# A change to a kernel

A Trainium2 kernel in raw Bass. Each change is traced through the code before it is run; then its result is given, and at the end why.

## The inputs

From the reference program:

~~~python
kernel_name = 'mk_gnn_resnorm_d4_gnn_r32_8e0280'
~~~

The reference program's inputs, by name, type and shape:

~~~text
x: float32 [3125, 256]
src: int32 [53125]
dst: int32 [53125]
edge_attr_128: float32 [53125, 128]
edge_type_16: int32 [53125]
L0_gnn_W1: float32 [256, 128]
L0_gnn_a1: float32 [1, 256]
L0_gnn_W2: float32 [256, 128]
L0_gnn_a2: float32 [1, 256]
L1_gnn_relvectors: float32 [16, 256]
L1_gnn_w_ih: float32 [768, 256]
L1_gnn_w_hh: float32 [768, 256]
L1_gnn_b_ih: float32 [768]
L1_gnn_b_hh: float32 [768]
L2_gnn_W: float32 [256, 256]
L2_gnn_b: float32 [256]
L2_gnn_mag_w: float32 [1, 256]
L2_gnn_mag_b: float32 [1]
L2_gnn_attn_w: float32 [1, 512]
L3_gnn_Wq1: float32 [256, 256]
L3_gnn_bq1: float32 [256]
L3_gnn_Wk1: float32 [256, 256]
L3_gnn_bk1: float32 [256]
L3_gnn_Wv1: float32 [256, 256]
L3_gnn_bv1: float32 [256]
L3_gnn_We1: float32 [128, 256]
L3_gnn_be1: float32 [256]
L3_gnn_Ws1: float32 [256, 256]
L3_gnn_bs1: float32 [256]
L3_gnn_Wq2: float32 [256, 256]
L3_gnn_bq2: float32 [256]
L3_gnn_Wk2: float32 [256, 256]
L3_gnn_bk2: float32 [256]
L3_gnn_Wv2: float32 [256, 256]
L3_gnn_bv2: float32 [256]
L3_gnn_We2: float32 [128, 256]
L3_gnn_be2: float32 [256]
L3_gnn_Ws2: float32 [256, 256]
L3_gnn_bs2: float32 [256]
~~~

## The kernel

This version passes the check below. Parts that the changes do not touch are left out, as marked.

~~~python
from contextlib import ExitStack
import concourse.bass as bass
from concourse import mybir
F32 = mybir.dt.float32
I32 = mybir.dt.int32
BF16 = mybir.dt.bfloat16
ALU = mybir.AluOpType
ACT = mybir.ActivationFunctionType
AX = mybir.AxisListType.X
P = 128
N, F = 3125, 256
E = 53125
NT = -(-N // P)
NP = NT * P
GRP = 5
NG = NT // GRP
# ... lines 17 to 31 left out
NB = 16
# ... lines 33 to 35 left out
LHW = 260
KVW = 256 + LHW
# ... lines 38 to 50 left out
class Chain:
    def __init__(self, eng, sem):
        self.eng, self.sem, self.n = eng, sem, 0
    def __call__(self, ins):
        self.n += 1
        ins.then_inc(self.sem, 1)
        self.eng.wait_ge(self.sem, self.n)
def graph_layers(nc, a, out):
    ctx = ExitStack()
    with ctx:
# ... lines 61 to 67 left out
        def sem(name):
            phase_sems.append(nc.alloc_semaphore(name=name))
            return phase_sems[-1]
# ... lines 71 to 94 left out
        H = room[:, :, 0:F]
# ... lines 96 to 112 left out
        small = sb("small", [P, 3, 16, GRP])
# ... lines 114 to 129 left out
        def group(t, i):
            return t[:, i * GRP:(i + 1) * GRP, :]
# ... lines 132 to 145 left out
        X = held(first_layers, "X", [P, NT, F])
# ... lines 147 to 179 left out
        def start_up():
            ld_x = [sem(f"ld_x{i}") for i in range(NG)]
            names = ("ld_w ld_d ld_s padded consts pads less_ready counted summed row_ready row_spread wprod_ready w_ready packed pk_out starts_ready starts_out starts_in "
                     "tiles_in tables_ready t_ready t_taken lo_ready lo_out u_in u_ready u_out u_back xt_ready xt_taken h_ready h_taken dve pool")
            (ld_w, ld_d, ld_s, padded, consts, pads, less_ready, counted, summed, row_ready, row_spread, wprod_ready, w_ready, packed, pk_out, starts_ready, starts_out, starts_in,
             tiles_in, tables_ready, t_ready, t_taken, lo_ready, lo_out, u_in, u_ready, u_out, u_back, xt_ready, xt_taken, h_ready, h_taken, dv, pl) = [sem("up_" + n) for n in names.split()]
            h_out = [sem(f"up_h_out{u}") for u in range(2)]
            with ExitStack() as scope:
# ... lines 188 to 219 left out
                with nc.Block() as block:
                    @block.sync
                    def _(sp):
# ... lines 223 to 227 left out
                        for i in range(NG):
                            tiles = slice(i * GRP, min(NT - 1, (i + 1) * GRP))
                            sp.dma_start(X[:, tiles, :], a["x"][tiles.start * P:tiles.stop * P, :].rearrange("(t p) f -> p t f", p=P)).then_inc(ld_x[i], 16)
                        sp.dma_start(X[0:TAIL, NT - 1, :], a["x"][(NT - 1) * P:N, :]).then_inc(ld_x[NG - 1], 16)
# ... lines 232 to 277 left out
                    def _(dve):
                        step = Chain(dve, dv)
# ... lines 280 to 282 left out
                        nc.vector.memset(X[:, NT - 1, :], 0.0).then_inc(padded, 1)
# ... lines 284 to 291 left out
                        for q in range(4):
                            for m in range(6):
                                last = nc.vector.tensor_scalar(less[:, q, m, :], blk_b[:, :], float(q * 6 + m + 1), None, ALU.is_lt)
                            last.then_inc(less_ready, 1)
# ... lines 296 to 365 left out
                    def _(pe):
                        def transposes(t):
# ... lines 368 to 371 left out
                            for k in range(2):
                                mm = nc.tensor.transpose(PS[6 + t % 2][:, k * P:(k + 1) * P], X[:, t, k * P:(k + 1) * P], ident[:, :])
# ... lines 374 to 404 left out
                    def _(act):
# ... lines 406 to 414 left out
                        for n in range(2):
                            for lr in range(2):
                                act.wait_ge(wprod_ready, 2 * n + lr + 1)
                                c = F + n + (0 if lr else 2)
                                for half in range(2):
                                    part = wprod[:, 2 * n + lr, half, :]
                                    last = nc.scalar.activation(part, part, ACT.Copy, accum_out=w0[:, half, c:c + 1])
                        last.then_inc(w_ready, 1)
# ... lines 423 to 435 left out
        def moments(dve, step, rows, q):
            stats = small[:, q, 8:14, :].rearrange("p a n -> p (a n)").rearrange("p (n a) -> p n a", n=GRP)
            mv = small[:, q, 14:16, :].rearrange("p a n -> p (a n)").rearrange("p (n a) -> p n a", n=GRP)
            for n in range(GRP):
                last = nc.vector.bn_stats(stats[:, n, :], rows[:, n, :])
            step(last)
            for n in range(GRP):
                last = nc.vector.bn_aggr(mv[:, n, :], stats[:, n, :])
            step(last)
            return nc.vector.tensor_scalar(small[:, q, 1, :], mv[:, :, 1], 1.0e-5, None, ALU.add)
        def normalize(step, out_rows, rows, q):
            mv = small[:, q, 14:16, :].rearrange("p a n -> p (a n)").rearrange("p (n a) -> p n a", n=GRP)
            step(nc.vector.reciprocal(small[:, q, 3, :], small[:, q, 2, :]))
            for n in range(GRP):
                last = nc.vector.tensor_scalar(out_rows[:, n, :], rows[:, n, :], mv[:, n, 0:1], small[:, q, 3, n:n + 1], ALU.subtract, ALU.mult)
            return last
# ... lines 452 to 459 left out
        RA = 32
# ... lines 461 to 465 left out
        def aggregate0():
            names = "lo_in0 lo_in1 lo_in2 lo_in3 oht_ready oh_ready z_terms z_ready w_ready rows_ready products added dve act".split()
            lo_in0, lo_in1, lo_in2, lo_in3, oht_ready, oh_ready, z_terms, z_ready, w_ready, rows_ready, products, added, dv, ac = [
                sem("a0_" + n) for n in names]
            lo_in = (lo_in0, lo_in1, lo_in2, lo_in3)
            oht_out = [sem(f"a0_oht_out{u}") for u in range(3)]
            ends_in, d_in, c_ready, c_out, c_in, f_ready, f_out, f_in = [sem("seg_" + n) for n in "ends_in d_in c_ready c_out c_in f_ready f_out f_in".split()]
# ... lines 473 to 480 left out
            with ExitStack() as scope:
# ... lines 482 to 486 left out
                with nc.Block() as block:
# ... lines 488 to 495 left out
                    def _(sp):
                        def segments(part):
                            if part == 0:
# ... lines 499 to 503 left out
                            elif part == 1:
# ... lines 505 to 507 left out
                            elif part == 2:
# ... lines 509 to 512 left out
                            elif part == 3:
                                sp.wait_ge(f_ready, 1)
                                for n in range(2):
                                    sp.dma_start(f_tab[n, :].rearrange("(b i) -> i b", i=NB), all_c[n * R:n * R + NB, :], allow_slow_non_contiguous=True).then_inc(f_out, 16)
                            elif part == 4:
# ... lines 518 to 531 left out
                    def _(dve):
                        step = Chain(dve, dv)
# ... lines 534 to 569 left out
                        def penalties(b):
# ... lines 571 to 575 left out
                            for n in (b, b + 1):
                                last = nc.vector.tensor_tensor_scan(pen_row[:, n, :], nextB[:, n, :], dB[:, n, :], 0.0, ALU.mult, ALU.max)
                            step(last)
                            nc.vector.tensor_scalar(pen_row[:, some, :], pen_row[:, some, :], BIG, -BIG, ALU.mult, ALU.add)
                        def segments(part):
                            if part == 0:
# ... lines 582 to 588 left out
                            elif part == 1:
# ... lines 590 to 593 left out
                                dve.sem_inc(f_ready, 1)
                            elif part == 2:
                                dve.wait_ge(f_in, 32)
                                step(nc.vector.memset(pen_tile[:, :, :, :, :], -BIG))
                                for n in range(2):
                                    for h in range(H3):
                                        last = nc.vector.tensor_copy(pen_tile[:, n, :, h, 1 - n:NB + 1 - n], c0[:, n, :].rearrange("o (b i) -> o b i", i=NB))
                                step(last)
# ... lines 602 to 607 left out
                        for g in range(NH):
                            blocks = tile_ints(block_i, g * HB, HB, mybir.EngineType.DVE, NT - 1)
                            add_window(4 * g, blocks)
                            if g + 1 < NH:
                                one_hots(g + 1)
                            add_window(4 * g + 1, blocks)
                            if g + 1 < NH:
                                logits(g + 1)
                            if g + 3 < NH:
                                one_hots_of_places(g + 3)
                            add_window(4 * g + 2, blocks)
                            add_window(4 * g + 3, blocks)
                            if 13 <= g < 20:
                                same_node(4 * (g - 13))
                            if 23 <= g < 37:
                                penalties(2 * (g - 23))
# ... lines 624 to 629 stand in the diff
                            s0 = g * HB % RA
                            act.wait_ge(z_ready, g + 1)
                            nc.scalar.activation(grow[:, s0:s0 + HB, F:F + 2], z[:, g % 2, :, :], ACT.Exp, scale=-1.0).then_inc(w_ready, 1)
                            act.wait_ge(w_ready, g + 1)
                            for u in range(HB):
                                for h in range(2):
                                    part = grow[:, s0 + u, h * P:(h + 1) * P]
                                    last = nc.scalar.activation(part, part, ACT.Copy, scale=grow[:, s0 + u, F + h:F + h + 1])
                                last.then_inc(rows_ready, 1)
                    @block.tensor
                    def _(pe):
                        def terms(g):
                            blocks = tile_ints(block_i, g * HB, HB, mybir.EngineType.PE, NT - 1)
                            pe.wait_ge(oht_ready, g + 1)
                            if g >= 2:
                                pe.wait_ge(z_ready, g - 1)
# ... lines 646 to 657 left out
                        def second(r, turn):
                            t, n = 2 * r + 1, window_no(r) + 1
                            pe.wait_ge(rows_ready, t + 1)
                            rows_of, ones_of = grow[:, t % RA, :], oh[:, t // HB % 2, t % HB, :]
                            if last_of_batch(r):
                                pe.wait_ge(added, n - WINS + 1)
                                nc.tensor.matmul(own_window_of(0, r, F + 2), ones_of, rows_of, start=True, stop=True, skip_group_check=True).then_inc(products, 1)
                            else:
                                nc.tensor.matmul(window_by_turn(0, r, turn, F + 2), ones_of, rows_of, start=False, stop=True, skip_group_check=True).then_inc(products, 1)
                        terms(0)
                        terms(1)
                        for r in range(PAIRS):
                            if r % 4 == 0:
                                turn = turns(r, 4)
                            if r % PB == 0:
                                first(r)
                            if not last_of_batch(r):
                                first(r + 1)
                            second(r, turn[r % 4])
                            if r % 4 == 1 and r // 4 + 2 < NH:
# ... lines 678 to 685 stand in the diff
                whh_r = held(scope, "whh_r", [P, 6, F])
                w2_r = held(scope, "w2_r", [P, 2, F])
                atail = held(scope, "atail", [P, 2, ED])
                rows = held(scope, "rows_f0", [P, 3, GRP, F])
                low = held(scope, "low_f0", [P, 2, GRP, F])
                acc_zero, first_spread = sem("f0_acc_zero"), sem("f0_first_spread")
                with nc.Block() as block:
# ... lines 693 to 699 stand in the diff
                        step = Chain(dve, dv)
                        def shares(i):
                            q, r = i % 3, rows[:, i % 3, :, :]
                            den = small[:, q, 4:6, :].rearrange("p h n -> p n h")
                            rden = small[:, q, 6:8, :].rearrange("p h n -> p n h")
                            step(nc.vector.tensor_scalar(den, group(acc, i)[:, :, F:F + 2], 1.0e-38, None, ALU.max))
                            step(nc.vector.reciprocal(small[:, q, 6:8, :], small[:, q, 4:6, :]))
                            step(nc.vector.tensor_tensor(r.rearrange("p n (h c) -> p n h c", h=2), group(acc, i)[:, :, 0:F].rearrange("p n (h c) -> p n h c", h=2),
                                                         rden.unsqueeze(3).broadcast_to([P, GRP, 2, P]), ALU.mult))
# ... lines 709 to 721 stand in the diff
                                shares(i)
                            if 0 <= i - 1 < NG:
                                sums(i - 1)
                            if i >= 2:
                                norm(i - 2)
                            if i == 1:
                                dve.wait_ge(first_spread, 1)
                                nc.vector.tensor_scalar(not_first[:, :], PS[0][:, 0:NBT], iota_p[:, 0:1], None, ALU.not_equal)
                                dve.wait_ge(u_ready, 4)
                                by_tile = PS[6][:, 0:EU].rearrange("q (j p) -> q j p", j=J)
                                nc.vector.tensor_scalar(in_first[:, :].rearrange("q (p j) -> q j p", j=J), by_tile, iota_p[:, 0:1], None, ALU.is_le)
                                nc.vector.tensor_scalar(in_next[:, :].rearrange("q (p j) -> q j p", j=J), by_tile, iota_p[:, 0:1], None, ALU.is_gt)
                    @block.tensor
                    def _(pe):
                        nc.tensor.matmul(PS[0][:, 0:NBT], ones[0:1, :], first0[:, :], start=True, stop=True).then_inc(first_spread, 1)
                        for n in range(3):
# ... lines 738 to 751 left out
                                        mm = nc.tensor.transpose(PS[4 + n % 2][:, o * P:(o + 1) * P], rows_w[:, half * 3 + o, k * P:(k + 1) * P], ident[:, :])
                                    mm.then_inc(wt_ready, 1)
                                    n += 1
                        for k in range(2):
                            pe.wait_ge(wt_taken, n - 1)
                            for o in range(2):
                                mm = nc.tensor.transpose(PS[4 + n % 2][:, o * P:(o + 1) * P], w2_r[:, o, k * P:(k + 1) * P], ident[:, :])
                            mm.then_inc(wt_ready, 1)
                            n += 1
                    @block.scalar
                    def _(act):
                        def take_weights(n0, n1):
                            for n in range(n0, n1):
                                act.wait_ge(wt_ready, n + 1)
                                if n < 8:
                                    m, k, half = n // 4, n // 2 % 2, n % 2
                                    nc.scalar.copy(wbig[:, m, k, half * 384:(half + 1) * 384], PS[4 + n % 2][:, 0:384]).then_inc(wt_taken, 1)
                                else:
                                    nc.scalar.copy(w2T[:, n - 8, 0:F], PS[4 + n % 2][:, 0:F]).then_inc(wt_taken, 1)
                        for i in range(NG + 1):
                            if i < NG:
                                act.wait_ge(low_ready, i + 1)
                                nc.scalar.activation(low[:, i % 2, :, :], low[:, i % 2, :, :], ACT.Exp).then_inc(e_ready, 1)
                            if i >= 1:
# ... lines 776 to 781 stand in the diff
                                    nc.scalar.copy(table[:, :].rearrange("q (p j) -> q j p", j=J), PS[n + 1][:, 0:EU].rearrange("q (j p) -> q j p", j=J))
                            if 2 <= i < 5:
                                take_weights((i - 2) * 4, min(10, (i - 1) * 4))
                    @block.sync
                    def _(sp):
                        sp.dma_start(wih_r[:, :, :], a["L1_gnn_w_ih"].rearrange("(o p) k -> p o k", p=P)).then_inc(ld_w, 16)
                        sp.dma_start(whh_r[:, :, :], a["L1_gnn_w_hh"].rearrange("(o p) k -> p o k", p=P)).then_inc(ld_w, 16)
                        sp.dma_start(w2_r[:, :, :], a["L2_gnn_W"].rearrange("(o p) k -> p o k", p=P)).then_inc(ld_w, 16)
                        sp.dma_start(relr[:, :], a["L1_gnn_relvectors"]).then_inc(ld_w, 16)
                        for n in range(2):
                            sp.dma_start(bc_a2[:, n, :], a["L2_gnn_attn_w"][:, n * F:(n + 1) * F].broadcast_to([P, F])).then_inc(ld_x, 16)
                        sp.dma_start(bc_b2[:, 0:F], a["L2_gnn_b"].unsqueeze(0).broadcast_to([P, F])).then_inc(ld_x, 16)
                        sp.dma_start(bc_b2[:, F:F + 1], a["L2_gnn_mag_b"].unsqueeze(0).broadcast_to([P, 1])).then_inc(ld_x, 16)
                        for k in range(2):
                            sp.dma_start(w2T[:, k, F:F + 1], a["L2_gnn_mag_w"][0:1, k * P:(k + 1) * P].rearrange("a p -> p a"),
                                         allow_slow_non_contiguous=True).then_inc(ld_x, 16)
                        sp.dma_start(bc_t[:, :], a["L1_gnn_b_ih"].unsqueeze(0).broadcast_to([P, 768])).then_inc(ld_x, 16)
# ... lines 799 to 804 left out
                        for i in range(NG):
                            sp.wait_ge(x_ready, i + 1)
                            sp.dma_start(table_rows(x_tab, i), group(X, i)).then_inc(x_out, 16)
                        sp.wait_ge(tail_out, 32)
                        sp.wait_ge(ld_x, 16 * 8)
                        sp.wait_ge(x_out, NG * 16)
        def aggregate1():
            a_in = [sem(f"a1_a_in{u}") for u in range(3)]
            aT_out = [sem(f"a1_aT_out{u}") for u in range(3)]
            names = "oh_ready products added at_ready at_taken fix_in fix_out dve".split()
            oh_ready, products, added, at_ready, at_taken, fix_in, fix_out, dv = [sem("a1_" + n) for n in names]
            xt_ready, xt_taken, gh_ready, gh_taken = [sem("a1_" + n) for n in "xt_ready xt_taken gh_ready gh_taken".split()]
            gh_out = [sem(f"a1_gh_out{u}") for u in range(2)]
# ... lines 818 to 822 left out
            with ExitStack() as scope:
# ... lines 824 to 831 left out
                with nc.Block() as block:
# ... lines 833 to 868 left out
                    def _(dve):
# ... lines 870 to 898 left out
                        step = Chain(dve, dv)
# ... lines 900 to 928 left out
                    def _(pe):
# ... lines 930 to 937 left out
                        def hidden_transposes(n):
                            if n >= 1:
                                pe.wait_ge(gh_taken, n)
                            for k in range(2):
                                mm = nc.tensor.transpose(PS[5][:, F + k * P:F + (k + 1) * P], X[:, n, k * P:(k + 1) * P], ident[:, :])
# ... lines 943 to 972 left out
        def finish1():
            names = """c_ready c_taken xt_ready xt_taken mm_ready mm_taken sig_ready tanh_ask tanh_ready var_ready std_ready x_ready z_used t2_ready t2_taken
                       p2_ready p2_taken squared nrm_ready h_ready acc_zero dve act"""
            (c_ready, c_taken, xt_ready, xt_taken, mm_ready, mm_taken, sig_ready, tanh_ask, tanh_ready, var_ready, std_ready, x_ready, z_used, t2_ready, t2_taken,
             p2_ready, p2_taken, squared, nrm_ready, h_ready, acc_zero, dv, ac) = [sem("f1_" + n) for n in names.split()]
            gh_first, gh_rest, gh_n, h_out = [[sem(f"f1_{n}{u}") for u in range(2)] for n in ("gh_first", "gh_rest", "gh_n", "h_out")]
# ... lines 979 to 982 left out
            with ExitStack() as scope:
# ... lines 984 to 993 left out
                with nc.Block() as block:
                    @block.gpsimd
                    def _(pool):
                        for i in range(NG):
                            pool.wait_ge(xt_ready, (i + 1) * GRP)
                            nc.gpsimd.memset(group(acc, i), 0.0).then_inc(acc_zero, 1)
                    @block.sync
                    def _(sp):
# ... lines 1002 to 1008 left out
                        for i in range(NG + 2):
# ... lines 1010 to 1013 left out
                            if j >= 0:
                                sp.wait_ge(h_ready, j + 1)
                                sp.dma_start(table_rows(h2_tab, j)[:, :, 0:F], group(H, j)).then_inc(h_out[j % 2], 16)
# ... lines 1017 to 1020 left out
                    def _(pe):
# ... lines 1022 to 1045 left out
                        def turn(s):
                            if s == 0:
                                pe.wait_ge(c_taken, NC)
                            if s % GRP == 0:
                                pe.wait_ge(x_ready, s // GRP + 1)
                            if s >= 1:
                                pe.wait_ge(t2_taken, s)
                            for k in range(2):
                                mm = nc.tensor.transpose(PS[6][:, k * P:(k + 1) * P], X[:, s, k * P:(k + 1) * P], ident[:, :])
# ... lines 1055 to 1075 left out
                    def _(act):
# ... lines 1077 to 1097 left out
                        def magnitudes(j):
                            act.wait_ge(squared, (j + 1) * GRP)
                            nc.scalar.activation(small[:, j % 3, 5, :], ss[:, j % 2, :, 3], ACT.Sqrt)
                            nc.scalar.activation(small[:, j % 3, 4, :], ss[:, j % 2, :, 0], ACT.Sigmoid).then_inc(nrm_ready, 1)
# ... lines 1102 to 1104 left out
                        for k in range(STEPS1):
# ... lines 1106 to 1121 left out
                            if n == 3 and 0 <= i < NG:
                                act.wait_ge(var_ready, i + 1)
                                nc.scalar.activation(small[:, i % 3, 2, :], small[:, i % 3, 1, :], ACT.Sqrt).then_inc(std_ready, 1)
                    @block.vector
                    def _(dve):
                        step = Chain(dve, dv)
# ... lines 1128 to 1135 left out
                        def begin_gates(i):
                            r, _, n_i, n_h = (gates[:, i % 2, :, q * F:(q + 1) * F] for q in range(4))
                            if i >= 1:
                                dve.wait_ge(x_ready, i)
# ... lines 1140 to 1143 left out
                        def combine(i):
                            u, z = (gates[:, i % 2, :, q * F:(q + 1) * F] for q in range(2))
                            dve.wait_ge(tanh_ready, i + 1)
                            nc.vector.scalar_tensor_tensor(u, z, 1.0, group(X, i), ALU.add, ALU.mult)
# ... lines 1148 to 1150 left out
                            moments(dve, step, nn, i % 3).then_inc(var_ready, 1)
# ... lines 1152 to 1158 left out
                        def scale(j):
# ... lines 1160 to 1163 left out
                            step(nc.vector.tensor_scalar(small[:, q, 5, :], small[:, q, 5, :], 1.0e-12, None, ALU.max))
                            step(nc.vector.reciprocal(small[:, q, 6, :], small[:, q, 5, :]))
                            step(nc.vector.scalar_tensor_tensor(small[:, q, 7, :], small[:, q, 4, :], 1.5, small[:, q, 6, :], ALU.mult, ALU.mult))
                            factor = small[:, q, 7, :]
                            nc.vector.tensor_tensor(s_tab[:, tiles, 0:1], ss[:, j % 2, :, 2:3], factor.unsqueeze(2), ALU.mult)
                            nc.vector.tensor_tensor(lasts[:, j % 2, :, 1:2], ss[:, j % 2, :, 1:2], factor.unsqueeze(2), ALU.mult)
                            for n in range(GRP):
                                last = nc.vector.tensor_scalar(H[:, j * GRP + n, :], H[:, j * GRP + n, :], factor[:, n:n + 1], None, ALU.mult)
                            step(last)
                            dve.sem_inc(h_ready, 1)
                        step(nc.vector.memset(lasts[:, :, :, :], 1.0))
                        for k in range(STEPS1):
# ... lines 1176 to 1184 left out
                            if n == 3 and 0 <= i - 2 < NG:
                                scale(i - 2)
                            if n == 4 and 0 <= i < NG:
                                dve.wait_ge(std_ready, i + 1)
                                normalize(step, group(X, i), nn, i % 3).then_inc(x_ready, 1)
# ... lines 1190 to 1198 left out
        class RunningSoftmax:
            def __init__(self, scope, tag, heads, least):
                self.heads, self.least = heads, least
                names = "x_in tops_ready tops_in carries_ready carries_in fac_ready fac_exp max_ready max_in d_ready w_ready fm_in fm_taken rescaled"
                (self.x_in, self.tops_ready, self.tops_in, self.carries_ready, self.carries_in, self.fac_ready, self.fac_exp, self.max_ready, self.max_in,
                 self.d_ready, self.w_ready, self.fm_in, self.fm_taken, self.rescaled) = [sem(f"{tag}_{n}") for n in names.split()]
# ... lines 1205 to 1226 left out
            def pe(self, pe, b, part, scores_ready, count):
                if part == 0:
# ... lines 1229 to 1234 left out
                elif part == 1:
                    pe.wait_ge(self.tops_ready, b + 1)
                    nc.tensor.transpose(self.cells(self.tops[:, 1:2 * H3 * CELLS + 1])[:, :, 0:NB], self.run[:, P - 1:P], ident[:, :]).then_inc(self.tops_in, 1)
                elif part == 2:
                    pe.wait_ge(self.carries_ready, b + 1)
                    nc.tensor.transpose(self.car, self.into[:, :, :].rearrange("o h i -> o (h i)"), ident[0:1, 0:1]).then_inc(self.carries_in, 1)
                elif part == 3:
                    pe.wait_ge(self.max_ready, b + 1)
                    nc.tensor.transpose(self.max2, self.top[:, :], ident[:, :]).then_inc(self.max_in, 1)
                elif part == 5:
# ... lines 1245 to 1250 left out
            def dve(self, dve, step, b, part):
                heads, R = self.heads, H3 * NB
                if part == 0:
                    dve.wait_ge(self.x_in, b + 1)
                    nc.vector.tensor_tensor_scan(self.run[:, :], pen_next[:, b, :], self.x, -BIG, ALU.add, ALU.max).then_inc(self.tops_ready, 1)
                elif part == 1:
# ... lines 1257 to 1269 left out
                elif part == 2:
# ... lines 1271 to 1274 left out
                elif part == 3:
# ... lines 1276 to 1289 left out
        def aggregate2():
            names = "oht_in0 oht_in1 oht_in2 oh_ready terms_ready sums_done rows_ready products added zeroed dve".split()
            oht_in0, oht_in1, oht_in2, oh_ready, terms_ready, sums_done, rows_ready, products, added, zeroed, dv = [
                sem("a2_" + n) for n in names]
            oht_in = (oht_in0, oht_in1, oht_in2)
            with ExitStack() as scope:
# ... lines 1296 to 1302 left out
                with nc.Block() as block:
# ... lines 1304 to 1317 left out
                    def _(dve):
                        step = Chain(dve, dv)
# ... lines 1320 to 1332 left out
                        def rescale(c, block_of_first):
# ... lines 1334 to 1336 left out
                            part = acc[:, ds(block_of_first, 1), 0:F + 1].rearrange("p a c -> p (a c)")
                            nc.vector.tensor_tensor(part, part, sm.fm[:, :].broadcast_to([P, F + 1]), ALU.mult).then_inc(sm.rescaled, 1)
# ... lines 1339 to 1371 left out
                    def _(act):
                        for b in range(SLOTS):
# ... lines 1374 to 1376 left out
                            for j in range(8):
                                for t in range(c * NB + 2 * j, c * NB + 2 * j + 2):
                                    if 2 * j < weighed(c):
                                        row = grow[:, t % R2, 0:F + 1]
                                        nc.scalar.activation(row, row, ACT.Copy, scale=w[:, c % 2, t % NB:t % NB + 1]).then_inc(rows_ready, 1)
# ... lines 1382 to 1417 left out
        class Projection:
            def __init__(self, scope, layer, rows, onto):
                ln = str(layer)
                self.layer, self.rows, self.onto = ln, rows, onto
                names = "ld_w xt_ready xt_taken mm_ready mm_taken hi_ready mid_ready low_ready rest1_ready rest2_ready".split()
                (self.ld_w, self.xt_ready, self.xt_taken, self.mm_ready, self.mm_taken,
                 self.hi_ready, self.mid_ready, self.low_ready, self.rest1_ready, self.rest2_ready) = [sem(f"p3{ln}_{n}") for n in names]
                self.q = held(scope, f"q{ln}", [P, 2 * GRP, F])
                self.rest = held(scope, f"rest{ln}", [P, 4, F])
                self.out_done = [sem(f"p3{ln}_out{u}") for u in range(2)]
# ... lines 1428 to 1452 left out
            def turn(self, pe, t):
                if t >= 2:
                    pe.wait_ge(self.xt_taken, t - 1)
                for k in range(2):
                    mm = nc.tensor.transpose(PS[6 + t % 2][:, k * P:(k + 1) * P], self.rows[:, t, k * P:(k + 1) * P], ident[:, :])
# ... lines 1458 to 1474 left out
            def round_queries(self, act, t):
# ... lines 1476 to 1481 left out
                if 0 <= t - 2 < NT:
                    act.wait_ge(self.rest2_ready, t - 1)
                    nc.scalar.copy(Q3[:, t - 2, 2, :], self.rest[:, (t - 2) % 4, :]).then_inc(self.low_ready, 1)
            def query_rests(self, pool, t):
                if t < NT:
                    pool.wait_ge(self.hi_ready, t + 1)
                    if t >= 4:
                        pool.wait_ge(self.low_ready, t - 3)
# ... lines 1490 to 1516 left out
        def factors(step, q):
            mv = small[:, q, 14:16, :].rearrange("p a n -> p (a n)").rearrange("p (n a) -> p n a", n=GRP)
            step(nc.vector.reciprocal(small[:, q, 3, :], small[:, q, 2, :]))
            return nc.vector.scalar_tensor_tensor(small[:, q, 0, :], mv[:, :, 0], -1.0, small[:, q, 3, :], ALU.mult, ALU.mult)
        def finish2():
            early.close()
            h_ready, n_ready, t_ask, t_ready, var_ready, std_ready, f_ready, x_ready, x_out, dv, ac = [
                sem("f2_" + n) for n in "h_ready n_ready t_ask t_ready var_ready std_ready f_ready x_ready x_out dve act".split()]
            with ExitStack() as scope:
# ... lines 1526 to 1528 left out
                pr = Projection(scope, 1, X, None)
                acc_zero = sem("f2_acc_zero")
                with nc.Block() as block:
                    @block.gpsimd
                    def _(pool):
                        for i in range(NG):
                            pool.wait_ge(h_ready, i + 1)
                            nc.gpsimd.memset(group(acc, i), 0.0).then_inc(acc_zero, 1)
# ... lines 1537 to 1542 left out
                    def _(dve):
                        step = Chain(dve, dv)
                        def combine(i):
                            q, r = i % 3, hc[:, i % 3, :, :]
                            step(nc.vector.tensor_scalar(small[:, q, 6, :].unsqueeze(2), group(acc, i)[:, :, F:F + 1], 1.0e-10, None, ALU.add))
                            step(nc.vector.reciprocal(small[:, q, 7, :], small[:, q, 6, :]))
                            if i >= 3:
                                dve.wait_ge(x_ready, i - 2)
                            for n in range(GRP):
                                t = i * GRP + n
                                last = nc.vector.scalar_tensor_tensor(r[:, n, :], acc[:, t, 0:F], small[:, q, 7, n:n + 1], H[:, t, :], ALU.mult, ALU.add)
                            last.then_inc(h_ready, 1)
                        def squash(i):
                            q = i % 3
                            dve.wait_ge(n_ready, i + 1)
                            step(nc.vector.tensor_scalar(small[:, q, 5, :], small[:, q, 4, :], 1.0e-15, None, ALU.max))
                            dve.sem_inc(t_ask, 1)
                            step(nc.vector.reciprocal(small[:, q, 6, :], small[:, q, 5, :]))
                            dve.wait_ge(t_ready, i + 1)
                            step(nc.vector.tensor_tensor(small[:, q, 6, :], small[:, q, 6, :], small[:, q, 7, :], ALU.mult))
                            norm, fac = small[:, q, 5, :], small[:, q, 7, :]
                            step(nc.vector.tensor_tensor(norm, small[:, q, 6, :], small[:, q, 4, :], ALU.mult))
                            step(nc.vector.tensor_scalar(fac, norm, 1.0e-8, None, ALU.add))
                            step(nc.vector.reciprocal(small[:, q, 2, :], fac))
                            step(nc.vector.tensor_scalar(fac, small[:, q, 2, :], 0.95, -1.0, ALU.mult, ALU.add))
                            step(nc.vector.tensor_scalar(norm, norm, 0.95, None, ALU.is_gt))
                            step(nc.vector.tensor_tensor(fac, fac, norm, ALU.mult))
                            step(nc.vector.scalar_tensor_tensor(fac, fac, 1.0, small[:, q, 6, :], ALU.add, ALU.mult))
                            r = hc[:, q, :, :]
                            for n in range(GRP):
                                last = nc.vector.scalar_tensor_tensor(r[:, n, :], r[:, n, :], small[:, q, 7, n:n + 1], X[:, i * GRP + n, :], ALU.mult, ALU.add)
                            step(last)
                            moments(dve, step, r, q).then_inc(var_ready, 1)
                        def norm(i):
                            dve.wait_ge(std_ready, i + 1)
                            factors(step, i % 3).then_inc(f_ready, 1)
# ... lines 1579 to 1596 left out
                    def _(act):
# ... lines 1598 to 1601 left out
                        def squares(i):
                            act.wait_ge(h_ready, i + 1)
                            for n in range(GRP):
                                last = nc.scalar.activation(sq[:, n, :], hc[:, i % 3, n, :], ACT.Square, accum_out=ss[:, i % 3, n:n + 1])
                            step(last)
                            nc.scalar.activation(small[:, i % 3, 4, :], ss[:, i % 3, :], ACT.Sqrt).then_inc(n_ready, 1)
                        squares(0)
                        squares(1)
                        for i in range(NG + 2):
                            q = i % 3
                            if i < NG:
                                act.wait_ge(t_ask, i + 1)
                                nc.scalar.activation(small[:, q, 7, :], small[:, q, 5, :], ACT.Tanh).then_inc(t_ready, 1)
                            copies(i - 2, 0, 1)
                            if i < NG:
                                act.wait_ge(var_ready, i + 1)
                                nc.scalar.activation(small[:, q, 2, :], small[:, q, 1, :], ACT.Sqrt).then_inc(std_ready, 1)
                            copies(i - 2, 1, 2)
                            if i < NG:
                                act.wait_ge(f_ready, i + 1)
                                for n in range(GRP):
                                    last = nc.scalar.activation(X[:, i * GRP + n, :], hc[:, q, n, :], ACT.Identity, bias=small[:, q, 0, n:n + 1], scale=small[:, q, 3, n:n + 1])
                                last.then_inc(x_ready, 1)
# ... lines 1625 to 1634 left out
                    def _(pe):
                        def turn(t):
                            if t % GRP == 0:
                                pe.wait_ge(x_ready, t // GRP + 1)
# ... lines 1639 to 1646 left out
                    def _(sp):
                        pr.load(sp)
                        for i in range(NG):
                            sp.wait_ge(x_ready, i + 1)
                            sp.dma_start(table_rows(x_tab, i), group(X, i)).then_inc(x_out, 16)
# ... lines 1652 to 1655 left out
                        sp.wait_ge(x_out, NG * 16)
        UB = 40
# ... lines 1658 to 1660 left out
        OHS = 10
# ... lines 1662 to 1671 left out
        def attend(layer):
            tag = f"t{layer}"
            names = "oht_in0 oht_in1 oht_in2 at_in0 at_in1 at_in2 oh_ready e_ready filled q_ready q_used sums_done msg_ready act_ready products added zeroed k_added v_added dve act".split()
            (oht_in0, oht_in1, oht_in2, at_in0, at_in1, at_in2, oh_ready, e_ready, filled, q_ready, q_used, sums_done, msg_ready, act_ready,
             products, added, zeroed, k_added, v_added, dv, ac) = [sem(f"{tag}_{n}") for n in names]
            oht_in, at_in = (oht_in0, oht_in1, oht_in2), (at_in0, at_in1, at_in2)
            edge_pairs, place = edge_order()
            with ExitStack() as scope:
# ... lines 1680 to 1686 left out
                with nc.Block() as block:
# ... lines 1688 to 1701 left out
                    def _(sp):
                        for g in range(NH):
                            if g >= 3:
                                sp.wait_ge(e_ready, max(place[p] for p in range(4 * (g - 3), 4 * (g - 2))) + 1)
# ... lines 1706 to 1710 left out
                    def _(dve):
                        step = Chain(dve, dv)
                        def add_edge_terms(p):
                            s = 2 * p % UB
                            e = PS[place[p] % 2][:, :].rearrange("p (v f) -> p v f", v=2)
                            dve.wait_ge(e_ready, place[p] + 1)
# ... lines 1717 to 1719 left out
                            part = u_rows[:, s:s + 2, :, 0:C3]
                            nc.vector.tensor_tensor(part, part, e.rearrange("p v (h c) -> p v h c", h=H3), ALU.add).then_inc(v_added, 1)
# ... lines 1722 to 1736 left out
                        def weigh_first_heads(g):
# ... lines 1738 to 1741 left out
                            part, weights = u_rows[:, u:u + HB, 0:heads, 0:C3], u_rows[:, u:u + HB, 0:heads, C3:C3 + 1]
                            nc.vector.tensor_tensor(part, part, weights.broadcast_to([P, HB, heads, C3]), ALU.mult).then_inc(msg_ready, 1)
# ... lines 1744 to 1747 left out
                        def rescale(c, block_of_first):
# ... lines 1749 to 1751 left out
                            part = acc[:, ds(block_of_first, 1), 0:LHW].rearrange("p a (h c) -> p (a h) c", h=H3)
                            nc.vector.tensor_tensor(part, part, sm.fm[:, :].unsqueeze(2).broadcast_to([P, H3, C3 + 1]), ALU.mult).then_inc(sm.rescaled, 1)
# ... lines 1754 to 1799 left out
                    def _(act):
                        def fill(p):
                            u = 2 * p % UB
                            e = PS[place[p] % 2][:, :].rearrange("p (v f) -> p v f", v=2)
                            act.wait_ge(e_ready, place[p] + 1)
# ... lines 1805 to 1809 left out
                        def one_hots(q):
# ... lines 1811 to 1813 left out
                            for v in range(2):
                                last = nc.scalar.activation(pair[:, v, :], iota_n[:, :], ACT.Abs, bias=dlocT[:, 2 * q + v:2 * q + v + 1], scale=-1.0)
                            step(last)
                            nc.scalar.activation(pair, pair, ACT.Relu, bias=ones[:, 0:1], scale=-1.0).then_inc(oh_ready, 1)
                        def weights(b):
                            act.wait_ge(sm.d_ready, b + 1)
                            for i in range(0, tiles_of(b), HB):
                                u = (b * NB + i) % UB
                                last = nc.scalar.activation(u_rows[:, u:u + HB, :, C3:C3 + 1].rearrange("p v h a -> p v (h a)"),
                                                            sm.d[:, :].rearrange("p (h i) -> p i h", h=H3)[:, i:i + HB, :], ACT.Exp)
                            last.then_inc(sm.w_ready, 1)
# ... lines 1825 to 1828 left out
                        for p in range(STEPS):
# ... lines 1830 to 1836 left out
                            if 0 <= q < PAIRS:
# ... lines 1838 to 1840 left out
                                for t in range(2 * q, 2 * q + 2) if q < ACT_PAIRS else ():
                                    for h in range(DVE_HEADS, H3):
                                        part = u_rows[:, t % UB, h, 0:C3]
                                        last = nc.scalar.activation(part, part, ACT.Copy, scale=u_rows[:, t % UB, h, C3:C3 + 1])
                                    last.then_inc(act_ready, 1)
# ... lines 1846 to 1848 left out
                    def _(pe):
                        def edge_terms(p):
# ... lines 1851 to 1853 left out
                            if j >= 2:
                                last = edge_pairs[j - 2]
                                if plain(last):
                                    pe.wait_ge(v_added, plains(last) + 1)
                                else:
                                    pe.wait_ge(filled, last + 1 - plains(last))
# ... lines 1860 to 1862 left out
                            mm.then_inc(e_ready, 1)
# ... lines 1864 to 1890 left out
                        def second(r, turn):
# ... lines 1892 to 1894 left out
                            ones_of, rows_of = oh[:, t % OHS, :], kv[:, t % UB, F:KVW]
                            if last_of_batch(r):
                                pe.wait_ge(added, n - WINS + 1)
                                nc.tensor.matmul(own_window_of(4, r, LHW), ones_of, rows_of, start=True, stop=True, skip_group_check=True).then_inc(products, 1)
                            else:
                                nc.tensor.matmul(window_by_turn(4, r, turn, LHW), ones_of, rows_of, start=False, stop=True, skip_group_check=True).then_inc(products, 1)
# ... lines 1901 to 1925 left out
        def sums_by_head(step, i, q, den, r):
            sums = group(acc, i)[:, :, 0:LHW].rearrange("p n (h c) -> p n h c", h=H3)
            step(nc.vector.tensor_scalar(den[:, q, 0, :, :], sums[:, :, :, C3], 1.0e-16, None, ALU.add))
            step(nc.vector.reciprocal(den[:, q, 1, :, :], den[:, q, 0, :, :]))
            for n in range(GRP):
                last = nc.vector.tensor_tensor(r[:, n, :].rearrange("p (h c) -> p h c", h=H3), sums[:, n, :, 0:C3],
                                               den[:, q, 1, n, :].unsqueeze(2).broadcast_to([P, H3, C3]), ALU.mult)
            step(last)
        def between():
            ld = [sem(f"b_ld{i}") for i in range(NG)]
            ld_x = [sem(f"b_ld_x{u}") for u in range(2)]
            h_ready, dv = [sem("b_" + n) for n in "h_ready dve".split()]
            with ExitStack() as scope:
                skip = held(scope, "skip_b", [P, NT, F])
                rows = held(scope, "rows_b", [P, 2, GRP, F])
# ... lines 1941 to 1943 left out
                acc_zero = sem("b_acc_zero")
                with nc.Block() as block:
                    @block.gpsimd
                    def _(pool):
                        for i in range(NG):
                            pool.wait_ge(h_ready, i + 1)
                            nc.gpsimd.memset(group(acc, i), 0.0).then_inc(acc_zero, 1)
# ... lines 1951 to 1956 left out
                    def _(sp):
                        def rows_of_x(i):
                            sp.dma_start(xr[:, i % 2, :, :], table_rows(x_tab, i)).then_inc(ld_x[i % 2], 16)
                        sp.dma_start(group(skip, 0), table_rows(skip_tab, 0)).then_inc(ld[0], 16)
                        pr.load(sp)
                        for i in range(1, NG):
                            sp.dma_start(group(skip, i), table_rows(skip_tab, i)).then_inc(ld[i], 16)
# ... lines 1964 to 1974 left out
                    def _(dve):
                        step = Chain(dve, dv)
                        def rest(i):
                            q, r = i % 2, rows[:, i % 2, :, :]
                            sums_by_head(step, i, q, den, r)
                            dve.wait_ge(ld[i], 16)
                            step(nc.vector.tensor_tensor(r, r, group(skip, i), ALU.add))
                            nc.vector.tensor_scalar(group(H, i), r, 0.0, None, ALU.max).then_inc(h_ready, 1)
# ... lines 1983 to 2012 left out
        def last_rows():
            ld = [sem(f"l_ld{i}") for i in range(NG)]
            var_ready, std_ready, f_ready, y_ready, y_out, dv = [sem("l_" + n) for n in "var_ready std_ready f_ready y_ready y_out dve".split()]
            with ExitStack() as scope:
                skip = held(scope, "skip_l", [P, NT, F])
                rows = held(scope, "rows_l", [P, 3, GRP, F])
                den = held(scope, "den_l", [P, 2, 2, GRP, H3])
                with nc.Block() as block:
                    @block.sync
                    def _(sp):
                        for i in range(NG):
                            sp.dma_start(group(skip, i), table_rows(skip2_tab, i)).then_inc(ld[i], 16)
                        for i in range(NG - 1):
                            sp.wait_ge(y_ready, (i + 1) * GRP)
                            rows_of = slice(i * GRP * P, (i + 1) * GRP * P)
                            sp.dma_start(out[rows_of, :].rearrange("(t p) f -> p t f", p=P), group(H, i)).then_inc(y_out, 16)
# ... lines 2029 to 2035 left out
                    def _(dve):
                        step = Chain(dve, dv)
                        def rest(i):
                            r = rows[:, i % 3, :, :]
# ... lines 2040 to 2043 left out
                            step(nc.vector.tensor_tensor(r, r, group(skip, i), ALU.add))
                            moments(dve, step, r, i % 3).then_inc(var_ready, 1)
                        for i in range(NG + 1):
                            if i < NG:
                                rest(i)
                            if i >= 1:
                                dve.wait_ge(std_ready, i)
                                factors(step, (i - 1) % 3).then_inc(f_ready, 1)
                    @block.scalar
                    def _(act):
                        for i in range(NG + 1):
                            if i < NG:
                                act.wait_ge(var_ready, i + 1)
                                nc.scalar.activation(small[:, i % 3, 2, :], small[:, i % 3, 1, :], ACT.Sqrt).then_inc(std_ready, 1)
                            if i >= 1:
                                q = (i - 1) % 3
                                act.wait_ge(f_ready, i)
                                for n in range(GRP):
                                    nc.scalar.activation(H[:, (i - 1) * GRP + n, :], rows[:, q, n, :], ACT.Identity, bias=small[:, q, 0, n:n + 1], scale=small[:, q, 3, n:n + 1]
# ... lines 2063 to 2086 left out
~~~

## The check

Each version is built for the chip and then run in the instruction-level simulator with its race detector on. The run must end, and the outputs must be finite and agree with the reference within bounds. A version can fail by a data race, a semaphore race, a deadlock, NaN or inf, wrong values, a read of memory that it has not written, or a refusal by the build. The simulator fills memory that was never written with NaN and refuses most reads of bytes that still belong to an earlier tile.

## Change 1, to the kernel above

~~~diff
--- before.py
+++ after.py
@@ -624,6 +624,9 @@
                             at = {10: 0, 22: 1, 40: 2}.get(g)
                             if at is not None:
                                 segments(at)
+                            if 42 <= g < 52 and g % 2 == 0:
+                                rows_of = group(X, (g - 42) // 2)
+                                nc.vector.tensor_scalar(rows_of, rows_of, -1.0, None, ALU.add)
                     @block.scalar
                     def _(act):
                         for g in range(NH):
@@ -678,8 +681,8 @@
                                 terms(r // 4 + 2)
             gathers_done(ET, RA)
         def finish0():
-            low_ready, e_ready, var_ready, std_ready, x_ready, x_out, dv = [
-                sem("f0_" + n) for n in "low_ready e_ready var_ready std_ready x_ready x_out dve".split()]
+            low_ready, e_ready, onto_x, var_ready, std_ready, f_ready, x_ready, x_out, dv = [
+                sem("f0_" + n) for n in "low_ready e_ready onto_x var_ready std_ready f_ready x_ready x_out dve".split()]
             ld_w, ld_x, wt_ready, wt_taken, u_ready, u_taken, padded, tail_out = [sem("f0w_" + n) for n in "ld_w ld_x wt_ready wt_taken u_ready u_taken padded tail_out".split()]
             with ExitStack() as scope:
                 wih_r = held(scope, "wih_r", [P, 6, F])
@@ -693,7 +696,9 @@
                     @block.gpsimd
                     def _(pool):
                         for i in range(NG):
-                            pool.wait_ge(low_ready, i + 1)
+                            pool.wait_ge(e_ready, i + 1)
+                            part = low[:, i % 2, :, :]
+                            nc.gpsimd.tensor_tensor(part, part, group(X, i), ALU.add).then_inc(onto_x, 1)
                             nc.gpsimd.memset(group(acc, i), 0.0).then_inc(acc_zero, 1)
                     @block.vector
                     def _(dve):
@@ -709,13 +714,12 @@
                             nc.vector.tensor_scalar(low[:, i % 2, :, :], r, 0.0, None, ALU.min).then_inc(low_ready, 1)
                         def sums(i):
                             r = rows[:, i % 3, :, :]
-                            dve.wait_ge(e_ready, i + 1)
+                            dve.wait_ge(onto_x, i + 1)
                             step(nc.vector.scalar_tensor_tensor(r, r, 0.0, low[:, i % 2, :, :], ALU.max, ALU.add))
-                            step(nc.vector.scalar_tensor_tensor(r, r, -1.0, group(X, i), ALU.add, ALU.add))
                             moments(dve, step, r, i % 3).then_inc(var_ready, 1)
                         def norm(i):
                             dve.wait_ge(std_ready, i + 1)
-                            normalize(step, group(X, i), rows[:, i % 3, :, :], i % 3).then_inc(x_ready, 1)
+                            factors(step, i % 3).then_inc(f_ready, 1)
                         nc.vector.memset(atail[:, 1, :], 0.0).then_inc(padded, 1)
                         for i in range(NG + 2):
                             if i < NG:
@@ -776,6 +780,10 @@
                                 act.wait_ge(var_ready, i)
                                 q = (i - 1) % 3
                                 nc.scalar.activation(small[:, q, 2, :], small[:, q, 1, :], ACT.Sqrt).then_inc(std_ready, 1)
+                                act.wait_ge(f_ready, i)
+                                for n in range(GRP):
+                                    last = nc.scalar.activation(X[:, (i - 1) * GRP + n, :], rows[:, q, n, :], ACT.Identity, bias=small[:, q, 0, n:n + 1], scale=small[:, q, 3, n:n + 1])
+                                last.then_inc(x_ready, 1)
                             if i == 1:
                                 for n, table in enumerate((dlocU, srcU, typU)):
                                     act.wait_ge(u_ready, n + 1)
~~~

### Trace

1. The hunks in order.
   - Hunk 1 (vector queue of `aggregate0`): for g = 42, 44, 46, 48, 50 a `tensor_scalar` adds -1.0 in place to groups 0 to 4 of `X`.
   - Hunk 2: new semaphores `onto_x` and `f_ready` in `finish0`.
   - Hunk 3 (gpsimd): waits `e_ready` instead of `low_ready`, adds `group(X, i)` onto `low[:, i % 2]`, increments `onto_x`, then clears `group(acc, i)`.
   - Hunk 4 (vector): `sums` waits `onto_x` and loses the op that added -1 and X. `norm` computes only `factors`, incrementing `f_ready`, and no longer writes X.
   - Hunk 5 (scalar): after the Sqrt, waits `f_ready` and applies five Identity activations that read `rows[:, q]` and `small[:, q, 0]`, `small[:, q, 3]` and write X. It then increments `x_ready`.

2. Hunk 1. NT = 25, GRP = 5, NG = 5, so (g - 42) // 2 gives 0, 1, 2, 3, 4, each group once, provided that NH exceeds 50. The definition of NH is left out. The op is fp32 SBUF to SBUF with exactly equal input and output, so no partial overlap arises. X was filled in `start_up`, with the padding of tile 24 cleared by `memset(X[:, NT - 1, :], 0.0)`. Its next printed reader is in the next block, and `pen_row` likewise leaves this block with a plain last write. Whether omitted lines of `aggregate0` read X is not printed.

3. Arithmetic. Before: max(r, 0) + exp(min(r, 0)) - 1 + X. After: low = exp(min(r, 0)) + (X - 1), then max(r, 0) + low. These are equal up to rounding. The normalisation (r - mean) * rstd becomes rstd * r + (-mean * rstd). `factors` writes `small[q, 3]` = 1 / std and `small[q, 0]` = -mean * rstd, and ACTIVATE computes func(scale * in + bias), as the Trainium skill's ScalarE page has it. The values hold if the order holds.

4. Hunk 3 operands. All three gpsimd operands are SBUF fp32 of [P, 5, 256], so there is no PSUM access. Could the pool read `low` before the Exp is done? `e_ready` is attached to the Exp, so i + 1 means that group i is complete. The pool's memset of `acc` now comes after `e_ready`, hence after `low_ready`, and the DVE's reads of `acc` in `shares(i)` precede that increment, with the `tensor_tensor` stepped. The memset shares no bytes with the add.

5. Reuse of `low`, two slots. `shares(2)` writes `low[0]`, last used by group 0. `sums(0)` in trip 1 waits `onto_x` >= 1, and its read is stepped. Hence the pool and the DVE are both through before trip 2. At `shares(4)`, `sums(2)` ran in trip 3. This closes by order.

6. X between pool and scalar. The pool reads group 0 and increments `onto_x` to 1; `sums(0)` waits for it, then come `var_ready` 1, `std_ready` 1 and `f_ready` 1, and only then does ACT write X group 0. For group 4 the same chain ends at `f_ready` 5. Sync waits `x_ready` i + 1, now incremented by the last of five in-order ACT instructions.

7. Does the new `act.wait_ge(f_ready, i)` form a cycle? ACT trip 1 first issues `e_ready` 2, then `std_ready` 1, then waits `f_ready` 1. DVE trip 1 waits `u_ready` 4; trip 2 runs `shares(2)`, `sums(1)` (needing `onto_x` 2, from `e_ready` 2, already given) and `norm(0)`, which gives `f_ready` 1. ACT's table copies now come later than DVE's wait for `u_ready` 4. The printed copy into `table` carries no increment, so no printed line makes PE's fourth increment wait on it; PE's lines there are left out. `take_weights` starts at ACT trip 2, which already needed `low_ready` 3, that is, a DVE past `u_ready` 4. In trip 3, `shares(3)`, `sums(2)` with `onto_x` 3 and `norm(1)` give `f_ready` 2 for ACT trip 2. The last, `norm(4)` at DVE trip 6, gives `f_ready` 5 for ACT trip 5. No cycle in the printed lines.

8. Reuse of `rows`, three slots. The old `norm` read `rows[:, i % 3]` on the DVE itself, ahead of the next `shares` on the same queue. That read has moved to ACT. Who holds `shares(i)` back until ACT has read group i - 3?
   - Trip 2 of the DVE: `shares(2)`, `sums(1)`, `norm(0)`. The last does `dve.wait_ge(std_ready, 1)` and `factors(step, 0).then_inc(f_ready, 1)`.
   - ACT, woken by `f_ready` >= 1, starts five activations reading `rows[:, 0, n, :]`, 256 elements each, every one with two [P, 1] pointer operands.
   - Trip 3 of the DVE: `shares(3)`, with q = 0 and `r = rows[:, 0, :, :]`. It has two small stepped ops on `small[:, 0, 4:8]` and then `tensor_tensor(r.rearrange(...), ...)`, which writes all of `rows[:, 0]`.

9. Search for a closing wait. The body of `shares` runs from its `q, r` line through den, rden, three stepped ops and, in the diff's context, the `low` line; it has no wait on ACT. The trip loop calls `shares(i)` right under `if i < NG:`. The steps wait only on the DVE's own `dv`. The latest ACT events seen by the DVE are `std_ready` 1 and, through `onto_x` 2, `e_ready` 2; both precede the activations on ACT's queue. `x_ready`, which would show that the read is done, is waited on only by sync in the printed lines. `finish2`, with the same three-slot scheme, does have `if i >= 3: dve.wait_ge(x_ready, i - 2)`; here nothing stands in its place.

10. Could time save it? By the Trainium skill's ScalarE figures an activation costs about 186 ns plus 0.833 ns per element, plus about 93 ns per pointer operand, less some overlap, so five take around two microseconds. Two ten-element DVE ops are much shorter. The write therefore lands among the reads, and in any case no semaphore edge orders them. The same happens for `shares(4)` on `rows[:, 1]` against ACT's group 1.

11. `small` with q = 0: `shares(3)` touches planes 4 to 7, while ACT reads 0 and 3. `moments` for group 3 writes planes 8 to 15 and plane 1 in trip 4, after `onto_x` 4, which stems from `e_ready` 4 in ACT trip 3, past the reads of group 0. `factors` for group 3 is later still. This closes.

12. Weighing. Deadlock and wrong arithmetic find no support in the printed lines. The unordered pair, ACT's reads of `rows[:, 0]` for group 0 against the DVE's write of `rows[:, 0]` in `shares(3)`, exists on every schedule and is the first to be met. The forecast is that the race detector stops this version at that buffer in `finish0`.

Verdict before the run: it fails with a data race (chance of passing: 4 in 100).

### Result

The version failed with a data race.

~~~text
RaceCondition: Single-core race (core 0)
WRITE(rows_f0) without proper synchronization with prior op READ(rows_f0) which is Activation instruction #1031, but this WRITE is only synchronized with Activation instructions through #1030.
Prior Instruction I-15593 : ACT Activation wait:S[f0_f_ready]>=1 out=[dt.float32@X_set:[[6400, 128], [1, 256]]] in=[dt.float32@rows_f0_set:[[3840, 128], [1, 256]], dt.float32@small_set:[[240, 128], [1, 1]], dt.float32@small_set+15:[[240, 128], [1, 1]], 0] func=ActivationFunctionType.Identity 
Current Instruction I-15454 : DVE TensorTensor wait:S[f0_dve]>=18 out=[dt.float32@rows_f0_set:[[3840, 128], [1, 1280]]] in=[dt.float32@acc_set+4080:[[6800, 128], [272, 5], [1, 256]], dt.float32@small_set+30:[[240, 128], [1, 5], [5, 2], [0, 128]]] op=AluOpType.mult  update:S[f0_dve]++1
~~~

## Trying a fix

Steps 8 and 9 found this: the message's ACT read, waiting `f0_f_ready` >= 1, is group 0's first Identity; the DVE TensorTensor at `f0_dve` >= 18 is the third op of `shares(3)`. The DVE must wait on `x_ready` before a `rows` slot is refilled.

~~~diff
--- before.py
+++ after.py
@@ -724,4 +724,6 @@
                         for i in range(NG + 2):
                             if i < NG:
+                                if i >= 3:
+                                    dve.wait_ge(x_ready, i - 2)
                                 shares(i)
                             if 0 <= i - 1 < NG:
~~~

`x_ready` i - 2 rides on the last of five in-order activations of group i - 3, so both refills, groups 3 and 4, are ordered. No cycle appears: `x_ready` 1 needs `f_ready` 1 from DVE trip 2, and `x_ready` 2 needs `f_ready` 2 from trip 3. The remaining risk is a second fault hidden behind the first, in left-out readers of `X`, or an NH too small for hunk 1. Chance of passing: 88 in 100.

The patched version passed the check.

The run confirms that `dve.wait_ge(x_ready, i - 2)` orders both slot refills without a deadlock; it was not run on a chip. The patch cures the fault and keeps the whole change. It gives up overlap of the two small ops of `shares(i)` with ACT's reads; just above the `tensor_tensor` would also do. The forecast's risks about readers of `X` and NH were guesses at left-out lines, and hunk 1 was not tested alone.

## Why change 1 failed

The rule is from the Trainium skill's architecture page: engines run in parallel, and unsynchronised access to the same memory is a real hazard. Before the change `normalize` read the slot on the vector queue itself, ahead of `shares(3)`. After it no wait orders the moved read before that write, so a chip may normalise overwritten rows; this was not run.

The trace in hindsight. The forecast was right, and steps 8 and 9 decided it. Step 10 is false in "five take around two microseconds": each is 186 + 213 + 186 = 585 ns, five give 2925, less four overlaps of 93, about 2.55 microseconds; the conclusion stands. The failing run supports step 7 up to the third op of `shares(3)`, and the patched version ran the later trips to the end. Step 2 rested on left-out lines for NH and other readers of X. The pass does not settle NH: a constant added to a whole row drops out when its mean is subtracted, so a missing -1.0 would change the normalised rows only by rounding. The second slot named, `rows[:, 1]` in `shares(4)`, has the same missing order, and the patched version's wait closes it too.

To carry over. When the last read of a rotating buffer moves to another engine, look for an order, by one wait or through a chain of waits, from that read's completion to the slot's next write. The semaphore that starts the read does not show that it has finished.
